# A change to a kernel

A Trainium2 kernel in raw Bass. Each change is traced through the code before it is run; then its result is given, and at the end why.

## The inputs

From the reference program:

~~~python
kernel_name = 'mk_seq_preln_d1_jaxref_r4_a0181b'
_drawn_inputs = setup_inputs
def setup_inputs(seed: int=0):
    np.random.seed(seed)
    _w = jnp.asarray
    def _L0_attn_setup():
        import jax, jax.numpy as jnp
        import numpy as np
        import math
        D_MODEL = 256
        NUM_HEADS = 16
        D_K = D_MODEL // NUM_HEADS
        THETA = 10000.0
        MAX_SEQ_LEN = 512
        B, S = (2, 512)
        def _trunc_normal(key, shape, std):
            x = jax.random.normal(key, shape, dtype=jnp.float32) * std
            return jnp.clip(x, -3.0 * std, 3.0 * std)
        def _rope(x):
            seq_len, d_k = (x.shape[-2], x.shape[-1])
            freqs = 1.0 / THETA ** (jnp.arange(0, d_k, 2, dtype=jnp.float32) / d_k)
            angles = jnp.arange(seq_len, dtype=jnp.float32)[:, None] * freqs[None, :]
            cos, sin = (jnp.cos(angles), jnp.sin(angles))
            x_even, x_odd = (x[..., 0::2], x[..., 1::2])
            x_even_rot = x_even * cos - x_odd * sin
            x_odd_rot = x_even * sin + x_odd * cos
            out = jnp.stack([x_even_rot, x_odd_rot], axis=-1)
            return out.reshape(x.shape)
        key = jax.random.key(seed)
        kx, kq, kk, kv, ko = jax.random.split(key, 5)
        std = math.sqrt(2.0 / (D_MODEL + D_MODEL))
        return {'x': jax.random.normal(kx, (B, S, D_MODEL), dtype=jnp.float32), 'Wq': _trunc_normal(kq, (D_MODEL, D_MODEL), std), 'Wk': _trunc_normal(kk, (D_MODEL, D_MODEL), std), 'Wv': _trunc_normal(kv, (D_MODEL, D_MODEL), std), 'Wo': _trunc_normal(ko, (D_MODEL, D_MODEL), std)}
    _L0_attn_in = _L0_attn_setup()
    def _L0_ffn_setup():
        import jax, jax.numpy as jnp
        import numpy as np
        B, S, D = (4, 512, 256)
        N_EXPERTS, EXPERT_SIZE = (16, 64)
        WIDTH = N_EXPERTS * EXPERT_SIZE
        key = jax.random.key(seed)
        k_x, k_w1, k_w2, k_g = jax.random.split(key, 4)
        x = jax.random.normal(k_x, (B, S, D), dtype=jnp.float32)
        w1 = jax.random.normal(k_w1, (D, WIDTH), dtype=jnp.float32) / np.sqrt(D).astype(np.float32)
        b1 = jnp.zeros((WIDTH,), dtype=jnp.float32)
        w2 = jax.random.normal(k_w2, (WIDTH, D), dtype=jnp.float32) / np.sqrt(WIDTH).astype(np.float32)
        b2 = jnp.zeros((D,), dtype=jnp.float32)
        return {'x': x, 'w1': w1, 'b1': b1, 'w2': w2, 'b2': b2}
    _L0_ffn_in = _L0_ffn_setup()
    _d = {'L0_attn_x': _L0_attn_in['x'], 'L0_attn_Wq': _L0_attn_in['Wq'], 'L0_attn_Wk': _L0_attn_in['Wk'], 'L0_attn_Wv': _L0_attn_in['Wv'], 'L0_attn_Wo': _L0_attn_in['Wo'], 'L0_ffn_w1': _L0_ffn_in['w1'], 'L0_ffn_b1': _L0_ffn_in['b1'], 'L0_ffn_w2': _L0_ffn_in['w2'], 'L0_ffn_b2': _L0_ffn_in['b2']}
    _x0 = _d['L0_attn_x']
    _d['L0_attn_x'] = jax.random.normal(jax.random.fold_in(jax.random.key(seed), 1), (4, 2048, 256), dtype=_x0.dtype)
    del _x0
    return _d
def setup_inputs(seed=0):
    import zlib
    import numpy as np
    out = dict(_drawn_inputs(seed))
    spreads = {'L0_ffn_b1': (0.0, 0.1), 'L0_ffn_b2': (0.0, 0.1)}
    factors = {}
    for name, (base, spread) in spreads.items():
        noise = np.random.default_rng([zlib.crc32(name.encode()), seed]).standard_normal(out[name].shape)
        drawn = base * np.exp(spread * noise) if base else spread * noise
        out[name] = jnp.asarray(drawn.astype(out[name].dtype))
    for name, factor in factors.items():
        out[name] = (out[name] * factor).astype(out[name].dtype)
    return out
~~~

## The kernel

This version passes the check below. Parts that the changes do not touch are left out, as marked.

~~~python
from contextlib import ExitStack
import numpy as np
import concourse.bass as bass
from concourse import mybir
ALU = mybir.AluOpType
ACT = mybir.ActivationFunctionType
AX = mybir.AxisListType
F32 = mybir.dt.float32
F16 = mybir.dt.float16
P = 128
B, S, D, H, F = 4, 2048, 256, 16, 1024
DK = D // H
CH = 512
NC = S // CH
TPC = CH // P
NCHUNK = B * NC
KD = D // P
KF = F // P
G = 4
NG = H // G
GC = G * DK
NIT = B * NG
EPS = 1e-5
SX = 64.0
SH = 16.0
SQK = SX * SX
ROLE_ROWS = 3 * DK
MAXROW = ROLE_ROWS
HROWS = 64
MROWS = 32
NP = G // 2
STEPS = [(c, kb) for c in range(NC) for kb in range(TPC * (c + 1))]
NS = len(STEPS)
CHUNK_END = [max(s for s in range(NS) if STEPS[s][0] == c) for c in range(NC)]
CHUNK_START = [min(s for s in range(NS) if STEPS[s][0] == c) for c in range(NC)]
HALF_STEP = CHUNK_END[NC // 2 - 1] + 1
PAIRS = NP * NS
NDIAG = NC * TPC
MASKED = -1e30
def is_diagonal(s):
    c, kb = STEPS[s]
    return kb >= TPC * c
def diagonals(s):
    return sum(is_diagonal(t) for t in range(s))
def terms(a_hi, a_lo, b_hi, b_lo):
    return ((a_hi, b_hi), (a_hi, b_lo), (a_lo, b_hi))
def load_m(sp, ops, qk_d, i, p):
    for j in range(G):
        rows = slice(MROWS * j, MROWS * j + DK)
        for qk, dst in ((0, ops.mq[rows, p]), (1, ops.mk[rows, p])):
            src = qk_d[bass.ds(i, 1), 0, qk, DK * j:DK * (j + 1), :].rearrange("a r t -> (a r) t")
            sp.dma_start(dst, src).then_inc(ops.m_in[p], 16)
def load_a(sp, ops, qk_d, i, p):
    for qk, roles in ((0, (0, 1, 0)), (1, (0, 0, 1))):
        for r, hl in enumerate(roles):
            for jj in range(2):
                rows = slice(HROWS * jj + DK * r, HROWS * jj + DK * (r + 1))
                dst = (ops.ak if qk else ops.aq)[rows, p]
                src = qk_d[bass.ds(i, 1), hl, qk].rearrange("a (jp jj r) t -> (a jj) r jp t", jj=2, r=DK)
                sp.dma_start(dst, src[jj]).then_inc(ops.a_in[p], 16)
def load_x(sp, ops, x, n, p):
    sp.dma_start(ops.xin[:, p], x[bass.ds(n * CH, CH), :].rearrange("(t p) d -> p t d", p=P)).then_inc(ops.x_in[p], 16)
def load_att(sp, ops, att_d, b, cc, p):
    for dst, hl in ((ops.att_hi, 0), (ops.att_lo, 1)):
        for g in range(NG):
            src = att_d[hl, bass.ds(NG * b + g, 1), :, cc * CH:(cc + 1) * CH].rearrange(
                "a (j r) t -> (a j) r t", r=2 * DK)[:, 0:DK, :]
            sp.dma_start(dst[GC * (g % 2):GC * (g % 2 + 1), p, g // 2, :], src).then_inc(ops.att_in[p], 16)
class Operands:
    def __init__(self, nc, ctx):
        self.mq = ctx.enter_context(nc.sbuf_tensor("mq", [P, 2, S], F16))
        self.mk = ctx.enter_context(nc.sbuf_tensor("mk", [P, 2, S], F16))
        self.aq = ctx.enter_context(nc.sbuf_tensor("aq", [P, 2, NP, S], F16))
        self.ak = ctx.enter_context(nc.sbuf_tensor("ak", [P, 2, NP, S], F16))
        self.ident = ctx.enter_context(nc.sbuf_tensor("ident_sb", [P, P], F32))
        self.mask = ctx.enter_context(nc.sbuf_tensor("mask_sb", [P, CH], F32))
        self.const_in = ctx.enter_context(nc.semaphore("const_in"))
        self.xin = ctx.enter_context(nc.sbuf_tensor("xin3", [P, 2, TPC, D], F32))
        self.att_hi = ctx.enter_context(nc.sbuf_tensor("att_hi", [P, 2, KD, CH], F16))
        self.att_lo = ctx.enter_context(nc.sbuf_tensor("att_lo", [P, 2, KD, CH], F16))
        self.x_in = [ctx.enter_context(nc.semaphore(f"x_in{p}")) for p in range(2)]
        self.att_in = [ctx.enter_context(nc.semaphore(f"att_in{p}")) for p in range(2)]
        self.m_in = [ctx.enter_context(nc.semaphore(f"m_in{p}")) for p in range(2)]
        self.a_in = [ctx.enter_context(nc.semaphore(f"a_in{p}")) for p in range(2)]
def stage1(nc, x, w_qkv, cos_d, sin_d, ident_d, mask_d, qk_d, v_d, ops):
    with ExitStack() as ctx:
        def sb(name, shape, dt):
            return ctx.enter_context(nc.sbuf_tensor(name, shape, dt))
        def sem(name):
            return ctx.enter_context(nc.semaphore(name))
        NW = 3 * D
# ... lines 92 to 111 left out
        ps = ctx.enter_context(nc.psum_tensor("s1_ps", [P, 8, CH], F32))
        XT_BANK, QK_BANK, V_BANK = 0, 2, 6
# ... lines 114 to 128 left out
        MANY = NC + 1
# ... lines 130 to 184 left out
        def _(pe):
            def transposes(n, p):
                pe.wait_ge(xn_done, n + 1)
                if not isinstance(n, int) or n > 0:
                    pe.wait_ge(xlo_done, n)
                for k in range(KD):
                    for t in range(TPC):
                        last = nc.tensor.transpose(ps[:, XT_BANK + k, t * P:(t + 1) * P],
                                                   xn[:, p, t, k * P:(k + 1) * P], ops.ident[:])
                last.then_inc(xt_ready, 1)
            def project_qk(n, p, g):
                pe.wait_ge(rot_read, NG * n + g + 1)
                mm = [(w, xt, k) for w, xt in terms(w_hi, w_lo, xt_hi, xt_lo) for k in range(KD)]
                for q, (w, xt, k) in enumerate(mm):
                    last = nc.tensor.matmul(ps[:, QK_BANK + g], w[:, k, 2 * GC * g:2 * GC * (g + 1)], xt[:, p, k],
                                            start=q == 0, stop=q == len(mm) - 1)
                last.then_inc(qk_ready, 1)
            def project_v(n, p):
                for pair in range(2):
                    pe.wait_ge(v_copied, 2 * n + pair + 1)
                    for t in range(2):
                        mm = [(xt, w, k) for xt, w in terms(xt_hi, xt_lo, w_hi, w_lo) for k in range(KD)]
                        for q, (xt, w, k) in enumerate(mm):
                            tt = 2 * pair + t
                            last = nc.tensor.matmul(ps[:, V_BANK + pair, t * D:(t + 1) * D],
                                                    xt[:, p, k, tt * P:(tt + 1) * P], w[:, k, 2 * D:3 * D],
                                                    start=q == 0, stop=q == len(mm) - 1)
                    last.then_inc(v_ready, 1)
            def step(n, cc, b, first, left):
                p = cc % 2
                pe.wait_ge(xlo_done, n + 1)
                project_qk(n, p, 0)
                project_qk(n, p, 1)
                if left > 1:
                    transposes(n + 1, 1 - p)
                project_qk(n, p, 2)
                project_qk(n, p, 3)
                project_v(n, p)
            pe.wait_ge(ident_in, 16)
            transposes(0, 0)
            pe.wait_ge(w_done, 1)
            steps(step, pe)
# ... lines 227 to 297 left out
        def _(pool):
            nc.gpsimd.memset(vst[:], 1.0 / SX).then_inc(v_preset, 1)
            for buffer in (ops.mq, ops.mk, ops.aq):
                nc.gpsimd.memset(buffer[:].bitcast(F32), 0.0).then_inc(ops_preset, 1)
            pool.wait_ge(trig_in, 32)
            with pool.Fori(0, B) as b:
                for cc in range(NC):
                    for g in range(NG):
                        u = NG * (NC * b + cc) + g
                        tok = slice(cc * CH, (cc + 1) * CH)
                        pool.wait_ge(rot_read, u + 1 + NG)
                        nc.gpsimd.tensor_tensor(rot_b[:, g], rot_b[:, g], sin[:, tok], ALU.mult).then_inc(rotsin_done, 1)
                        pool.wait_ge(rotsin_done, u + 1)
                        nc.gpsimd.tensor_tensor(rot_a[:, g], rot_a[:, g], rot_b[:, g], ALU.add).then_inc(rot_done, 1)
        @block.scalar
        def _(act):
# ... lines 314 to 339 left out
            def stage_v(n, pair):
                act.wait_ge(v_ready, 2 * n + pair + 1)
                act.wait_ge(v_out[pair], 16 * (n + 1))
                nc.scalar.activation(vst[:, pair, :, :, 0:DK],
                                     ps[:, V_BANK + pair].rearrange("p (t h e) -> p t h e", t=2, e=DK),
                                     ACT.Copy, scale=1.0 / SQK).then_inc(v_copied, 1)
            def step(n, cc, b, first, left):
                p = cc % 2
                if not first:
# ... lines 349 to 363 left out
            for n in range(2):
# ... lines 365 to 367 left out
                if n == 0:
                    act.wait_ge(w_in, 16)
                    nc.scalar.activation(w_hi[:], w_f[:], ACT.Copy, scale=SX).then_inc(whi_done, 1)
                    hi_xt(0, 0)
            act.wait_ge(v_preset, 1)
# ... lines 373 to 377 left out
def stage2(nc, x, qk_d, v_d, att_d, weight_ds, weights, ops):
    with ExitStack() as ctx:
        def sb(name, shape, dt):
            return ctx.enter_context(nc.sbuf_tensor(name, shape, dt))
        def sem(name):
            return ctx.enter_context(nc.semaphore(name))
        ident, mask = ops.ident, ops.mask
        mq, mk, aq, ak, m_in, a_in = ops.mq, ops.mk, ops.aq, ops.ak, ops.m_in, ops.a_in
        v = sb("s2_v", [P, 2, S // P, G, 2 * DK], F32)
        part = sb("s2_part", [P, 2, G, 8, NC], F32)
        qmax = sb("s2_qmax", [P, 2, G * 8], F32)
        nrow = sb("s2_nrow", [G * 8, 2, P], F16)
        prob = sb("s2_prob", [P, 2, G, CH], F32)
# ... lines 391 to 398 left out
        ps = ctx.enter_context(nc.psum_tensor("s2_ps", [P, 8, CH], F32))
        M_BANK, NM, S_BANK, SB, O_BANK = 0, 2, 4, 3, 7
        A_DMAS = 2 * 3 * 2
        part_preset = sem("s2_part_preset")
        v_in = [sem(f"s2_v_in{p}") for p in range(2)]
        m_ready, m_read = sem("s2_m_ready"), sem("s2_m_read")
# ... lines 405 to 408 left out
        s_ready, p_done, mask_done = sem("s2_s_ready"), sem("s2_p_done"), sem("s2_mask_done")
        pv_done, o_copied = sem("s2_pv_done"), sem("s2_o_copied")
# ... lines 411 to 413 left out
        M_BEFORE, M_ITER = PAIRS + 1, PAIRS + 2
        ROWS2_STEP, ROWS1_STEP = CHUNK_START[1] + 1, HALF_STEP + 1
        TURN_STEP = [CHUNK_START[2] + 2, CHUNK_START[2] + 5, CHUNK_START[3] + 3, CHUNK_START[1] + 1]
        BACK, SPLIT = 2, 4
        LATE = NC - 1
        ST = G * NS
        def m_use(i, s, pair):
            return M_BEFORE + i * M_ITER + NP * s + pair + (s > ROWS2_STEP) + (s > ROWS1_STEP)
        def rows_use(i, half):
            s = (ROWS1_STEP, ROWS2_STEP)[half]
            return M_BEFORE + i * M_ITER + NP * (s + 1) + (half == 0)
        assert 2 * M_ITER % NM == 0
        def bank_of(p, local):
            return M_BANK + 2 * ((M_BEFORE + p * M_ITER + local) % NM)
        def m_bank(p, s, pair):
            return bank_of(p, NP * s + pair + (s > ROWS2_STEP) + (s > ROWS1_STEP))
        def rows_bank(p, half):
            s = (ROWS1_STEP, ROWS2_STEP)[half]
            return bank_of(p, NP * (s + 1) + (half == 0))
        def second_rows_use(i, last):
            return M_BEFORE + i * M_ITER if last else rows_use(i, 1)
        def second_rows_bank(p, last):
            return bank_of(p, 0) if last else rows_bank(p, 1)
        def s_bank(s, j):
            return S_BANK + (G * s + j) % SB
        def read_before(i, s, j):
            u = G * s + j
            last_in_bank = u - SB if u >= SB else max(t for t in range(ST) if t % SB == u) - ST
            return ST * i + last_in_bank + 1
        def qtile(s):
            c, kb = STEPS[s]
            if is_diagonal(s):
                return TPC * (c + 1) - 1 - (kb - TPC * c), c
            return TPC * c + kb // c, kb % c
        block = ctx.enter_context(nc.Block())
        @block.sync
        def _(sp):
# ... lines 451 to 453 left out
            def rows(i, p, half, use):
                sp.wait_ge(m_read, NM + use + 1)
                for j in range(G):
                    row = HROWS * (j % 2) + MAXROW
                    sp.dma_start(aq[row:row + 1, p, j // 2, half * S // 2:(half + 1) * S // 2],
                                 nrow[8 * j:8 * j + 8, half, :]).then_inc(rows_in[half], 16)
            def store(i, c):
                sp.wait_ge(ylo_done, NC * i + c + 1 + 2)
                for hl, src in ((1, y_lo), (0, y_hi)):
                    dst = att_d[hl, bass.ds(i, 1), :, c * CH:(c + 1) * CH].rearrange("a p t -> (a p) t")
                    sp.dma_start(dst, src[:, c % 2]).then_inc(y_out[c % 2], 16)
            def iteration(i, p, first=False, last=False, load2=True):
                if load2:
                    sp.wait_ge(m_ready, M_BEFORE + i * M_ITER)
                    load_m(sp, ops, qk_d, i + 2, p)
                rows(i, p, 1, second_rows_use(i, last))
                if not first:
                    store(i - 1, NC - 1)
                if not last:
                    if not first:
                        sp.wait_ge(pv_done, NS * i + 2)
                    load_a(sp, ops, qk_d, i + 1, 1 - p)
                    load_v(i + 1, 1 - p)
                store(i, 0)
                if not last:
                    rows(i + 1, 1 - p, 0, rows_use(i, 0))
                if last:
                    for q in range(2):
                        sp.wait_ge(y_out[q], 32 * NG * NC // 2)
                    for n in range(2):
                        load_x(sp, ops, x, n, n)
                        load_att(sp, ops, att_d, 0, n, n)
                store(i, 1)
                store(i, 2)
            load_v(0, 0)
            for dst, src in zip(w_f, weight_ds):
                sp.dma_start(dst[:], src.rearrange("(k p) n -> p k n", p=P)).then_inc(w_in, 16)
            rows(0, 0, 0, M_BEFORE - 1)
            iteration(0, 0, first=True)
# ... lines 493 to 499 left out
            for p in range(2):
                sp.wait_ge(y_out[p], 16 * 2 * NIT * NC // 2)
        @block.tensor
        def _(pe):
            def max_pair(p, s, pair, use, bank):
                qt, kc = qtile(s)
                w = min(CH, (qt + 1) * P - kc * CH)
                pe.wait_ge(m_read, use + 1)
                for jj in range(2):
                    row = MROWS * (2 * pair + jj)
                    last = nc.tensor.matmul(ps[:, bank + jj, 0:w], mq[row:row + MROWS, p, qt * P:(qt + 1) * P],
                                            mk[row:row + MROWS, p, kc * CH:kc * CH + w], start=True, stop=True)
                last.then_inc(m_ready, 1)
            def max_rows(half, use, bank, qmax_count):
                pe.wait_ge(qmax_done, qmax_count)
                pe.wait_ge(m_read, use + 1)
                nc.tensor.transpose(ps[0:G * 8, bank, 0:P], qmax[:, half, :], ident[:]).then_inc(m_ready, 1)
            def score_tile(i, p, s, j):
                c, kb = STEPS[s]
                q0 = max(0, kb - TPC * c) * P
                pe.wait_ge(p_done, G + read_before(i, s, j))
                rows = slice(HROWS * (j % 2), HROWS * (j % 2 + 1))
                nc.tensor.matmul(ps[:, s_bank(s, j), q0:CH], ak[rows, p, j // 2, kb * P:(kb + 1) * P],
                                 aq[rows, p, j // 2, c * CH + q0:(c + 1) * CH], start=True, stop=True
                                 ).then_inc(s_ready, 1)
            def pv_step(i, p, s):
                c, kb = STEPS[s]
                q0 = max(0, kb - TPC * c) * P
                if kb == 0:
                    pe.wait_ge(o_copied, NC * i + c)
                if is_diagonal(s):
                    pe.wait_ge(mask_done, G * (NDIAG * i + diagonals(s) + 1))
                else:
                    pe.wait_ge(p_done, ST * i + G * s + G + G)
                for j in range(G):
                    last = nc.tensor.matmul(ps[32 * j:32 * j + 32, O_BANK, q0:CH], v[:, p, kb, j, :],
                                            prob[:, s % 2, j, q0:CH], start=kb == 0, stop=kb == TPC * (c + 1) - 1)
                last.then_inc(pv_done, 1)
            def iteration(i, p, use, first=False, last=False):
                pe.wait_ge(a_in[p], A_DMAS * 16 * (use + 1))
                pe.wait_ge(v_in[p], 16 * (use + 1))
                pe.wait_ge(rows_in[0], 16 * G * (i + 1))
                for s in range(NS):
                    if s == HALF_STEP:
                        pe.wait_ge(rows_in[1], 16 * G * (i + 1))
                    if not last:
                        if s == 0:
                            pe.wait_ge(m_in[1 - p], 128 * (use + (1 if p else 0) + 1))
                        max_pair(1 - p, s, 0, m_use(i, s, 0), m_bank(p, s, 0))
                    for j in range(SB):
                        score_tile(i, p, s, j)
                    if s > 0:
                        pv_step(i, p, s - 1)
                    elif not first:
                        pv_step(i - 1, 1 - p, NS - 1)
                    score_tile(i, p, s, G - 1)
                    if not last:
                        max_pair(1 - p, s, 1, m_use(i, s, 1), m_bank(p, s, 1))
                    if s == ROWS2_STEP:
                        max_rows(1, second_rows_use(i, last), second_rows_bank(p, last),
                                 2 * i + 2)
                    if s == ROWS1_STEP and not last:
                        max_rows(0, rows_use(i, 0), rows_bank(p, 0), 2 * i + 3)
            pe.wait_ge(m_in[0], 128)
            for s in range(NS):
                for pair in range(NP):
                    use = NP * s + pair + (s > ROWS1_STEP)
                    max_pair(0, s, pair, use, M_BANK + 2 * (use % NM))
                if s == ROWS1_STEP:
                    use = NP * (s + 1)
                    max_rows(0, use, M_BANK + 2 * (use % NM), 1)
            iteration(0, 0, 0, first=True)
# ... lines 572 to 575 left out
            pv_step(NIT - 1, 1, NS - 1)
        @block.vector
        def _(dve):
            def max_of_pair(s, pair, use, bank):
                qt, kc = qtile(s)
                w = min(CH, (qt + 1) * P - kc * CH)
                dve.wait_ge(m_ready, use + 1)
                if kc < qt // TPC:
                    nc.vector.tensor_reduce(part[:, qt // 8, 2 * pair:2 * pair + 2, qt % 8, kc], ps[:, bank:bank + 2, 0:w],
                                            AX.X, ALU.max).then_inc(m_read, 1)
                    return
                for jj in range(2):
                    dve.sem_inc(masking, 1)
                    last = nc.vector.tensor_tensor_reduce(
                        out=ps[:, bank + jj, 0:w], in0=ps[:, bank + jj, 0:w], in1=mask[:, CH - w:CH], scale=1.0,
                        scalar=MASKED, op0=ALU.add, op1=ALU.max,
                        accum_out=part[:, qt // 8, 2 * pair + jj, qt % 8, kc:kc + 1])
                last.then_inc(m_read, 1)
            def max_of_half(half, read):
                dve.wait_ge(m_read, read)
                nc.vector.tensor_reduce(qmax[:, half, :], part[:, half].rearrange("p j q k -> p (j q) k"), AX.X, ALU.max
                                        ).then_inc(qmax_done, 1)
            def rows_out(i, half, use, bank):
                dve.wait_ge(m_ready, use + 1)
                dve.wait_ge(rows_in[half], 16 * G * i)
                nc.vector.tensor_scalar(nrow[:, half, :], ps[0:G * 8, bank, 0:P], -1.0 / SQK, None, ALU.mult
                                        ).then_inc(m_read, 1)
            def turn(i, c):
                dve.wait_ge(o_copied, NC * i + c + 1)
                nc.vector.transpose(ot[:, c % 2].rearrange("p b r -> p (b r)"), o_sb[:, c % 2]).then_inc(ot_done, 1)
            def invert_sums(i, c):
                dve.wait_ge(ot_done, NC * i + c + 1)
                nc.vector.reciprocal(rsum[:, c % 2, :], ot[:, c % 2, :, DK]).then_inc(rsum_done, 1)
            def turn_back(i, c):
                dve.wait_ge(yt_done, NC * i + c + 1)
                nc.vector.transpose(y_sb[:, c % 2], yt[:, c % 2].rearrange("p b r -> p (b r)")).then_inc(y_done, 1)
            def iteration(i, p, first=False, last=False):
                for s in range(NS):
                    for pair in range(NP):
                        if not last:
                            max_of_pair(s, pair, m_use(i, s, pair), m_bank(p, s, pair))
                        if pair == 0:
                            for c in range(NC):
                                if s == TURN_STEP[c] + 1 and not (first and c == LATE):
                                    invert_sums(i - (c == LATE), c)
                    if s == ROWS2_STEP - 1:
                        max_of_half(1, NM + M_BEFORE + i * M_ITER)
                    if s == ROWS2_STEP:
                        rows_out(i, 1, second_rows_use(i, last), second_rows_bank(p, last))
                    if s == HALF_STEP and not last:
                        max_of_half(0, NM + m_use(i, HALF_STEP, 0))
                    if s == ROWS1_STEP and not last:
                        rows_out(i + 1, 0, rows_use(i, 0), rows_bank(p, 0))
                    for c in range(NC):
                        if first and c == LATE:
                            continue
                        if s == TURN_STEP[c]:
                            turn(i - (c == LATE), c)
                        if s == TURN_STEP[c] + BACK:
                            turn_back(i - (c == LATE), c)
            dve.sem_inc(m_read, NM)
            nc.vector.memset(part[:], -3e38).then_inc(part_preset, 1)
            dve.wait_ge(ops.const_in, 16)
            dve.wait_ge(part_preset, 1)
            for s in range(NS):
                for pair in range(NP):
                    use = NP * s + pair + (s > ROWS1_STEP)
                    max_of_pair(s, pair, use, M_BANK + 2 * (use % NM))
                if s == HALF_STEP:
                    max_of_half(0, NM + NP * HALF_STEP)
                if s == ROWS1_STEP:
                    use = NP * (s + 1)
                    rows_out(0, 0, use, M_BANK + 2 * (use % NM))
            iteration(0, 0, first=True)
            for u in range(NIT // 2 - 1):
                iteration(2 * u + 1, 1)
                iteration(2 * u + 2, 0)
            iteration(NIT - 1, 1, last=True)
# ... lines 654 to 657 left out
        def _(act):
            def copy_o(i, c):
                act.wait_ge(pv_done, NS * i + CHUNK_END[c] + 1 + 2)
                act.wait_ge(ylo_done, NC * i + c + 1)
                nc.scalar.copy(o_sb[:, c % 2], ps[:, O_BANK]).then_inc(o_copied, 1)
            def y_split(i, c):
                act.wait_ge(y_done, NC * i + c + 1)
                act.wait_ge(y_out[c % 2], 32 * (2 * i + c // 2))
                nc.scalar.copy(y_hi[:, c % 2], y_sb[:, c % 2]).then_inc(yhi_done, 1)
            def iteration(i, first=False):
                for s in range(NS):
                    c, kb = STEPS[s]
                    q0 = max(0, kb - TPC * c) * P
                    act.wait_ge(pv_done, NS * i + s + 1)
                    for j in range(G):
                        act.wait_ge(s_ready, ST * i + G * s + j + 1)
                        nc.scalar.activation(prob[:, s % 2, j, q0:CH], ps[:, s_bank(s, j), q0:CH], ACT.Exp,
                                             scale=1.0 / (SQK * DK ** 0.5)).then_inc(p_done, 1)
                    if s == 0 and not first:
                        copy_o(i - 1, NC - 1)
                    for cc in range(NC):
                        if cc != LATE and s == CHUNK_END[cc] + 1:
                            copy_o(i, cc)
                        if s == TURN_STEP[cc] + SPLIT and not (first and cc == LATE):
                            y_split(i - (cc == LATE), cc)
            act.sem_inc(p_done, G)
            iteration(0, first=True)
            for u in range(NIT // 2 - 1):
                iteration(2 * u + 1)
                iteration(2 * u + 2)
            iteration(NIT - 1)
            copy_o(NIT - 1, NC - 1)
            y_split(NIT - 1, NC - 1)
        @block.gpsimd
        def _(pool):
            pool.sem_inc(pv_done, 2)
            pool.sem_inc(ylo_done, 2)
            def mask_step(i, s):
                c, kb = STEPS[s]
                q0 = (kb - TPC * c) * P
                for j in range(G):
                    block = prob[:, s % 2, j, q0:q0 + P]
                    pool.wait_ge(p_done, ST * i + G * s + j + 1 + G)
                    pool.sem_inc(selecting, 1)
                    nc.gpsimd.affine_select(out=block, in_=block, compare_op=ALU.is_ge, fill=0.0, base=0,
                                            pattern=[[1, P]], channel_multiplier=-1).then_inc(mask_done, 1)
            def divide(i, c):
                pool.wait_ge(rsum_done, NC * i + c + 1)
                nc.gpsimd.tensor_tensor(yt[:, c % 2], ot[:, c % 2],
                                        rsum[:, c % 2, :].unsqueeze(2).to_broadcast([P, CH // 32, 32]), ALU.mult
                                        ).then_inc(yt_done, 1)
            def y_split(i, c):
                pool.wait_ge(yhi_done, NC * i + c + 1)
                nc.gpsimd.tensor_tensor(y_lo[:, c % 2], y_sb[:, c % 2], y_hi[:, c % 2], ALU.subtract).then_inc(ylo_done, 1)
            def iteration(i, first=False):
                for s in range(NS):
                    if is_diagonal(s):
                        mask_step(i, s)
                    for c in range(NC):
                        if first and c == LATE:
                            continue
                        if s == TURN_STEP[c] + 1:
                            divide(i - (c == LATE), c)
                        if s == TURN_STEP[c] + SPLIT:
                            y_split(i - (c == LATE), c)
            pool.wait_ge(w_in, 16 * len(w_f))
            for q, (f, (hi, lo)) in enumerate(zip(w_f, weights)):
                flat = "p k n -> p (k n)"
                f, hi, lo = f[:].rearrange(flat), hi[:].rearrange(flat), lo[:].rearrange(flat)
                nc.gpsimd.tensor_scalar(f, f, SX, None, ALU.mult).then_inc(w_scaled, 1)
                pool.wait_ge(w_scaled, q + 1)
                nc.gpsimd.tensor_copy(hi, f).then_inc(whi_done, 1)
                pool.wait_ge(whi_done, q + 1)
                nc.gpsimd.tensor_tensor(lo, f, hi, ALU.subtract).then_inc(w_done, 1)
            iteration(0, first=True)
            for i in range(1, NIT):
                iteration(i)
            divide(NIT - 1, NC - 1)
            y_split(NIT - 1, NC - 1)
def stage3(nc, x, att_d, weights, b1, b2, out, ops):
    with ExitStack() as ctx:
        def sb(name, shape, dt):
            return ctx.enter_context(nc.sbuf_tensor(name, shape, dt))
        def sem(name):
            return ctx.enter_context(nc.semaphore(name))
# ... lines 743 to 747 left out
        ident, xin, att_hi, att_lo, x_in, att_in = ops.ident, ops.xin, ops.att_hi, ops.att_lo, ops.x_in, ops.att_in
# ... lines 749 to 759 left out
        ps = ctx.enter_context(nc.psum_tensor("s3_ps", [P, 8, CH], F32))
        A_BANK, XT_BANK, H_BANK, Y_BANK = 0, 2, 4, 6
# ... lines 762 to 769 left out
        NPAIR = NCHUNK // 2
        block = ctx.enter_context(nc.Block())
        @block.sync
        def _(sp):
            def step(b, cc, last):
                n, p = NC * b + cc, cc % 2
                if not (last and cc >= NC - 2):
                    sp.wait_ge(x2_done, 2 * (n + 1) + 2)
                    load_x(sp, ops, x, n + 2, p)
                    if cc + 2 < NC:
                        load_att(sp, ops, att_d, b, cc + 2, p)
                    else:
                        load_att(sp, ops, att_d, b + 1, cc + 2 - NC, p)
                for pair in range(2):
                    sp.wait_ge(y_done, 2 * n + pair + 1 + 2)
                    sp.dma_start(out[bass.ds(n * CH + pair * 2 * P, 2 * P), :].rearrange("(t p) d -> p t d", p=P),
                                 y[:, p, 2 * pair:2 * pair + 2]).then_inc(y_out[p], 16)
            sp.dma_start(b1_in[:], b1).then_inc(w_in, 16)
            sp.dma_start(b2_all[:], b2.rearrange("(a d) -> a d", a=1).to_broadcast([P, D])).then_inc(w_in, 16)
            with sp.Fori(0, B - 1) as b:
                for cc in range(NC):
                    step(b, cc, False)
            for cc in range(NC):
                step(B - 1, cc, True)
            for p in range(2):
                sp.wait_ge(y_out[p], 32 * (NPAIR + 1))
# ... lines 796 to 929 left out
        def _(act):
            def std_of(n, p):
                act.wait_ge(mv_done, n + 1)
                nc.scalar.activation(std[:, p, :], mv[:, p, :, 1], ACT.Sqrt, bias=eps[:], scale=1.0 / SX ** 2
                                     ).then_inc(std_done, 1)
            def hi_xt(n, p):
                act.wait_ge(xt_ready, n + 1)
                for k in range(KD):
                    last = nc.scalar.copy(xt_hi[:, p, k], ps[:, XT_BANK + k])
                last.then_inc(xhi_done, 1)
            def relu(n, f):
                act.wait_ge(h_ready, KF * n + f + 1)
                act.wait_ge(hlo_done, KF * n + f + 1)
                nc.scalar.activation(h_f[:, f % 2], ps[:, H_BANK + f % 2], ACT.Relu, bias=b1_s[:, f:f + 1],
                                     scale=SH / SQK).then_inc(h_done, 1)
            def step(n, p, last=False):
                for f in range(KF):
                    relu(n, f)
                if not last:
                    std_of(n + 1, 1 - p)
                    hi_xt(n + 1, 1 - p)
            act.sem_inc(h_done, 2)
            act.wait_ge(preset, 2)
            std_of(0, 0)
            hi_xt(0, 0)
            with act.Fori(0, NPAIR - 1) as u:
                step(2 * u, 0)
                step(2 * u + 1, 1)
            step(NCHUNK - 2, 0)
            step(NCHUNK - 1, 1, last=True)
        @block.gpsimd
        def _(pool):
            def add_b2(n, p):
                pool.wait_ge(x2_done, 2 * (n + 1) + 2)
                if not isinstance(n, int) or n > 1:
                    pool.wait_ge(y_done, 2 * n)
                for t in range(TPC):
                    last = nc.gpsimd.tensor_tensor(x2b[:, p, t], x2[:, p, t], b2_all[:], ALU.add)
                last.then_inc(x2b_done, 1)
            pool.wait_ge(w_in, 32)
            add_b2(0, 0)
            add_b2(1, 1)
            with pool.Fori(1, NPAIR) as u:
                add_b2(2 * u, 0)
                add_b2(2 * u + 1, 1)
def layer(nc, x, wqkv, wo, w1, b1, w2, b2, cos_d, sin_d, ident_d, mask_d, out):
    qk_d = nc.dram_tensor("qk_scratch", (NIT, 2, 2, GC, S), F16, kind="Internal").ap()
    v_d = nc.dram_tensor("v_scratch", (P, S // P, NIT, G * 2 * DK), F32, kind="Internal").ap()
    att_d = nc.dram_tensor("att_scratch", (2, NIT, P, S), F16, kind="Internal").ap()
    with ExitStack() as ctx:
        weights = [[ctx.enter_context(nc.sbuf_tensor(f"{name}_{part}", [P, k, n], F16)) for part in ("hi", "lo")]
# ... lines 981 to 993 left out
    mask = np.concatenate([np.zeros((P, CH - P)), np.where(r[None, :] > r[:, None], MASKED, 0.0)], axis=1)
    return {"cos": cos, "sin": sin, "ident": np.eye(P, dtype=np.float32), "mask": mask.astype(np.float32)}
def kernel(L0_attn_x, L0_attn_Wq, L0_attn_Wk, L0_attn_Wv, L0_attn_Wo, L0_ffn_w1, L0_ffn_b1, L0_ffn_w2, L0_ffn_b2):
# ... lines 997 to 999 left out
    cols = []
# ... lines 1001 to 1012 left out
    args = [nc.dram_tensor(name, a.shape, mybir.dt.from_np(a.dtype), kind="ExternalInput").ap()
            for name, a in arrays.items()]
    out = nc.dram_tensor("out", (B * S, D), F32, kind="ExternalOutput").ap()
# ... lines 1016 to 1019 left out
~~~

## The check

Each version is built for the chip and then run in the instruction-level simulator with its race detector on. The run must end, and the outputs must be finite and agree with the reference within bounds. A version can fail by a data race, a semaphore race, a deadlock, NaN or inf, wrong values, a read of memory that it has not written, or a refusal by the build. The simulator fills memory that was never written with NaN and refuses most reads of bytes that still belong to an earlier tile.

## Change 1, to the kernel above

~~~diff
--- before.py
+++ after.py
@@ -27,14 +27,13 @@
 ROLE_ROWS = 3 * DK
 MAXROW = ROLE_ROWS
 HROWS = 64
-MROWS = 32
 NP = G // 2
 STEPS = [(c, kb) for c in range(NC) for kb in range(TPC * (c + 1))]
 NS = len(STEPS)
 CHUNK_END = [max(s for s in range(NS) if STEPS[s][0] == c) for c in range(NC)]
 CHUNK_START = [min(s for s in range(NS) if STEPS[s][0] == c) for c in range(NC)]
 HALF_STEP = CHUNK_END[NC // 2 - 1] + 1
-PAIRS = NP * NS
+UNITS = G * NS
 NDIAG = NC * TPC
 MASKED = -1e30
 def is_diagonal(s):
@@ -46,8 +45,8 @@
     return ((a_hi, b_hi), (a_hi, b_lo), (a_lo, b_hi))
 def load_m(sp, ops, qk_d, i, p):
     for j in range(G):
-        rows = slice(MROWS * j, MROWS * j + DK)
-        for qk, dst in ((0, ops.mq[rows, p]), (1, ops.mk[rows, p])):
+        rows = slice(HROWS * (j % 2), HROWS * (j % 2) + DK)
+        for qk, dst in ((0, ops.mq[rows, p, j // 2]), (1, ops.mk[rows, p, j // 2])):
             src = qk_d[bass.ds(i, 1), 0, qk, DK * j:DK * (j + 1), :].rearrange("a r t -> (a r) t")
             sp.dma_start(dst, src).then_inc(ops.m_in[p], 16)
 def load_a(sp, ops, qk_d, i, p):
@@ -68,8 +67,8 @@
             sp.dma_start(dst[GC * (g % 2):GC * (g % 2 + 1), p, g // 2, :], src).then_inc(ops.att_in[p], 16)
 class Operands:
     def __init__(self, nc, ctx):
-        self.mq = ctx.enter_context(nc.sbuf_tensor("mq", [P, 2, S], F16))
-        self.mk = ctx.enter_context(nc.sbuf_tensor("mk", [P, 2, S], F16))
+        self.mq = ctx.enter_context(nc.sbuf_tensor("mq", [P, 2, NP, S], F16))
+        self.mk = ctx.enter_context(nc.sbuf_tensor("mk", [P, 2, NP, S], F16))
         self.aq = ctx.enter_context(nc.sbuf_tensor("aq", [P, 2, NP, S], F16))
         self.ak = ctx.enter_context(nc.sbuf_tensor("ak", [P, 2, NP, S], F16))
         self.ident = ctx.enter_context(nc.sbuf_tensor("ident_sb", [P, P], F32))
@@ -397,7 +396,7 @@
         y_lo = sb("s2_y_lo", [P, 2, CH], F16)
         w_f = [sb(f"s2_w{q}_f", hi.shape, F32) for q, (hi, lo) in enumerate(weights)]
         ps = ctx.enter_context(nc.psum_tensor("s2_ps", [P, 8, CH], F32))
-        M_BANK, NM, S_BANK, SB, O_BANK = 0, 2, 4, 3, 7
+        M_BANK, NM, S_BANK, SB, O_BANK = 0, 4, 4, 3, 7
         A_DMAS = 2 * 3 * 2
         part_preset = sem("s2_part_preset")
         v_in = [sem(f"s2_v_in{p}") for p in range(2)]
@@ -411,29 +410,26 @@
         ot_done, rsum_done, yt_done = sem("s2_ot_done"), sem("s2_rsum_done"), sem("s2_yt_done")
         y_done, yhi_done, ylo_done = sem("s2_y_done"), sem("s2_yhi_done"), sem("s2_ylo_done")
         y_out = [sem(f"s2_y_out{p}") for p in range(2)]
-        M_BEFORE, M_ITER = PAIRS + 1, PAIRS + 2
+        ROWS_TILES = 2
+        M_BEFORE, M_ITER = UNITS + ROWS_TILES, UNITS + 2 * ROWS_TILES
         ROWS2_STEP, ROWS1_STEP = CHUNK_START[1] + 1, HALF_STEP + 1
         TURN_STEP = [CHUNK_START[2] + 2, CHUNK_START[2] + 5, CHUNK_START[3] + 3, CHUNK_START[1] + 1]
         BACK, SPLIT = 2, 4
         LATE = NC - 1
         ST = G * NS
-        def m_use(i, s, pair):
-            return M_BEFORE + i * M_ITER + NP * s + pair + (s > ROWS2_STEP) + (s > ROWS1_STEP)
+        def rows_before(s):
+            return ROWS_TILES * ((s > ROWS2_STEP) + (s > ROWS1_STEP))
+        def m_use(i, s, j):
+            return M_BEFORE + i * M_ITER + G * s + j + rows_before(s)
         def rows_use(i, half):
             s = (ROWS1_STEP, ROWS2_STEP)[half]
-            return M_BEFORE + i * M_ITER + NP * (s + 1) + (half == 0)
-        assert 2 * M_ITER % NM == 0
-        def bank_of(p, local):
-            return M_BANK + 2 * ((M_BEFORE + p * M_ITER + local) % NM)
-        def m_bank(p, s, pair):
-            return bank_of(p, NP * s + pair + (s > ROWS2_STEP) + (s > ROWS1_STEP))
-        def rows_bank(p, half):
-            s = (ROWS1_STEP, ROWS2_STEP)[half]
-            return bank_of(p, NP * (s + 1) + (half == 0))
+            return M_BEFORE + i * M_ITER + G * (s + 1) + ROWS_TILES * (half == 0)
         def second_rows_use(i, last):
             return M_BEFORE + i * M_ITER if last else rows_use(i, 1)
-        def second_rows_bank(p, last):
-            return bank_of(p, 0) if last else rows_bank(p, 1)
+        def first_use(s, j):
+            return G * s + j + ROWS_TILES * (s > ROWS1_STEP)
+        def bank_of(use):
+            return M_BANK + use % NM
         def s_bank(s, j):
             return S_BANK + (G * s + j) % SB
         def read_before(i, s, j):
@@ -452,7 +448,7 @@
                 sp.dma_start(v[:, p].rearrange("p k j e -> p k (j e)"),
                              v_d[:, :, bass.ds(i, 1), :].rearrange("p k a n -> p k (a n)")).then_inc(v_in[p], 16)
             def rows(i, p, half, use):
-                sp.wait_ge(m_read, NM + use + 1)
+                sp.wait_ge(m_read, NM + use + ROWS_TILES)
                 for j in range(G):
                     row = HROWS * (j % 2) + MAXROW
                     sp.dma_start(aq[row:row + 1, p, j // 2, half * S // 2:(half + 1) * S // 2],
@@ -501,19 +497,22 @@
                 sp.wait_ge(y_out[p], 16 * 2 * NIT * NC // 2)
         @block.tensor
         def _(pe):
-            def max_pair(p, s, pair, use, bank):
+            def max_pair(p, s, pair, use):
                 qt, kc = qtile(s)
                 w = min(CH, (qt + 1) * P - kc * CH)
-                pe.wait_ge(m_read, use + 1)
                 for jj in range(2):
-                    row = MROWS * (2 * pair + jj)
-                    last = nc.tensor.matmul(ps[:, bank + jj, 0:w], mq[row:row + MROWS, p, qt * P:(qt + 1) * P],
-                                            mk[row:row + MROWS, p, kc * CH:kc * CH + w], start=True, stop=True)
-                last.then_inc(m_ready, 1)
-            def max_rows(half, use, bank, qmax_count):
+                    rows = slice(HROWS * jj, HROWS * (jj + 1))
+                    if is_diagonal(s):
+                        pe.wait_ge(m_read, use + jj + 1)
+                    elif jj == 0:
+                        pe.wait_ge(m_read, use + 2)
+                    nc.tensor.matmul(ps[:, bank_of(use + jj), 0:w], mq[rows, p, pair, qt * P:(qt + 1) * P],
+                                     mk[rows, p, pair, kc * CH:kc * CH + w], start=True, stop=True).then_inc(m_ready, 1)
+            def max_rows(half, use, qmax_count):
                 pe.wait_ge(qmax_done, qmax_count)
-                pe.wait_ge(m_read, use + 1)
-                nc.tensor.transpose(ps[0:G * 8, bank, 0:P], qmax[:, half, :], ident[:]).then_inc(m_ready, 1)
+                pe.wait_ge(m_read, use + ROWS_TILES)
+                nc.tensor.transpose(ps[0:G * 8, bank_of(use), 0:P], qmax[:, half, :], ident[:]
+                                    ).then_inc(m_ready, ROWS_TILES)
             def score_tile(i, p, s, j):
                 c, kb = STEPS[s]
                 q0 = max(0, kb - TPC * c) * P
@@ -522,84 +521,92 @@
                 nc.tensor.matmul(ps[:, s_bank(s, j), q0:CH], ak[rows, p, j // 2, kb * P:(kb + 1) * P],
                                  aq[rows, p, j // 2, c * CH + q0:(c + 1) * CH], start=True, stop=True
                                  ).then_inc(s_ready, 1)
-            def pv_step(i, p, s):
+            def pv_step(i, p, s, part):
                 c, kb = STEPS[s]
                 q0 = max(0, kb - TPC * c) * P
-                if kb == 0:
-                    pe.wait_ge(o_copied, NC * i + c)
-                if is_diagonal(s):
-                    pe.wait_ge(mask_done, G * (NDIAG * i + diagonals(s) + 1))
-                else:
-                    pe.wait_ge(p_done, ST * i + G * s + G + G)
+                half = (CH - q0) // 2
+                if part == 0:
+                    if kb == 0:
+                        pe.wait_ge(o_copied, NC * i + c)
+                    if is_diagonal(s):
+                        pe.wait_ge(mask_done, G * (NDIAG * i + diagonals(s) + 1))
+                    else:
+                        pe.wait_ge(p_done, ST * i + G * s + G + G)
+                cols = slice(q0 + half * part, q0 + half * (part + 1))
                 for j in range(G):
-                    last = nc.tensor.matmul(ps[32 * j:32 * j + 32, O_BANK, q0:CH], v[:, p, kb, j, :],
-                                            prob[:, s % 2, j, q0:CH], start=kb == 0, stop=kb == TPC * (c + 1) - 1)
-                last.then_inc(pv_done, 1)
-            def iteration(i, p, use, first=False, last=False):
+                    last = nc.tensor.matmul(ps[32 * j:32 * j + 32, O_BANK, cols], v[:, p, kb, j, :],
+                                            prob[:, s % 2, j, cols], start=kb == 0 and part == 0,
+                                            stop=kb == TPC * (c + 1) - 1 and part == 1)
+                if part == 1:
+                    last.then_inc(pv_done, 1)
+            def value_step(i, p, s, part):
+                if s > 0:
+                    pv_step(i, p, s - 1, part)
+                elif i > 0:
+                    pv_step(i - 1, 1 - p, NS - 1, part)
+            def iteration(i, p, use, last=False):
                 pe.wait_ge(a_in[p], A_DMAS * 16 * (use + 1))
                 pe.wait_ge(v_in[p], 16 * (use + 1))
                 pe.wait_ge(rows_in[0], 16 * G * (i + 1))
                 for s in range(NS):
                     if s == HALF_STEP:
                         pe.wait_ge(rows_in[1], 16 * G * (i + 1))
+                    score_tile(i, p, s, 0)
+                    score_tile(i, p, s, 1)
                     if not last:
                         if s == 0:
                             pe.wait_ge(m_in[1 - p], 128 * (use + (1 if p else 0) + 1))
-                        max_pair(1 - p, s, 0, m_use(i, s, 0), m_bank(p, s, 0))
-                    for j in range(SB):
-                        score_tile(i, p, s, j)
-                    if s > 0:
-                        pv_step(i, p, s - 1)
-                    elif not first:
-                        pv_step(i - 1, 1 - p, NS - 1)
-                    score_tile(i, p, s, G - 1)
+                        max_pair(1 - p, s, 0, m_use(i, s, 0))
+                    score_tile(i, p, s, 2)
+                    value_step(i, p, s, 0)
+                    score_tile(i, p, s, 3)
                     if not last:
-                        max_pair(1 - p, s, 1, m_use(i, s, 1), m_bank(p, s, 1))
+                        max_pair(1 - p, s, 1, m_use(i, s, 2))
+                    value_step(i, p, s, 1)
                     if s == ROWS2_STEP:
-                        max_rows(1, second_rows_use(i, last), second_rows_bank(p, last),
-                                 2 * i + 2)
+                        max_rows(1, second_rows_use(i, last), 2 * i + 2)
                     if s == ROWS1_STEP and not last:
-                        max_rows(0, rows_use(i, 0), rows_bank(p, 0), 2 * i + 3)
+                        max_rows(0, rows_use(i, 0), 2 * i + 3)
             pe.wait_ge(m_in[0], 128)
             for s in range(NS):
                 for pair in range(NP):
-                    use = NP * s + pair + (s > ROWS1_STEP)
-                    max_pair(0, s, pair, use, M_BANK + 2 * (use % NM))
+                    max_pair(0, s, pair, first_use(s, 2 * pair))
                 if s == ROWS1_STEP:
-                    use = NP * (s + 1)
-                    max_rows(0, use, M_BANK + 2 * (use % NM), 1)
-            iteration(0, 0, 0, first=True)
+                    max_rows(0, G * (s + 1), 1)
+            iteration(0, 0, 0)
             for u in range(NIT // 2 - 1):
                 iteration(2 * u + 1, 1, u)
                 iteration(2 * u + 2, 0, u + 1)
             iteration(NIT - 1, 1, NIT // 2 - 1, last=True)
-            pv_step(NIT - 1, 1, NS - 1)
+            pv_step(NIT - 1, 1, NS - 1, 0)
+            pv_step(NIT - 1, 1, NS - 1, 1)
         @block.vector
         def _(dve):
-            def max_of_pair(s, pair, use, bank):
+            def max_of_step(s, pair, use):
                 qt, kc = qtile(s)
                 w = min(CH, (qt + 1) * P - kc * CH)
-                dve.wait_ge(m_ready, use + 1)
-                if kc < qt // TPC:
-                    nc.vector.tensor_reduce(part[:, qt // 8, 2 * pair:2 * pair + 2, qt % 8, kc], ps[:, bank:bank + 2, 0:w],
-                                            AX.X, ALU.max).then_inc(m_read, 1)
+                if not is_diagonal(s):
+                    dve.wait_ge(m_ready, use + 2)
+                    nc.vector.tensor_reduce(part[:, qt // 8, 2 * pair:2 * pair + 2, qt % 8, kc],
+                                            ps[:, bank_of(use):bank_of(use) + 2, 0:w], AX.X, ALU.max).then_inc(m_read, 2)
                     return
                 for jj in range(2):
+                    bank = bank_of(use + jj)
+                    dve.wait_ge(m_ready, use + jj + 1)
                     dve.sem_inc(masking, 1)
-                    last = nc.vector.tensor_tensor_reduce(
-                        out=ps[:, bank + jj, 0:w], in0=ps[:, bank + jj, 0:w], in1=mask[:, CH - w:CH], scale=1.0,
+                    nc.vector.tensor_tensor_reduce(
+                        out=ps[:, bank, 0:w], in0=ps[:, bank, 0:w], in1=mask[:, CH - w:CH], scale=1.0,
                         scalar=MASKED, op0=ALU.add, op1=ALU.max,
-                        accum_out=part[:, qt // 8, 2 * pair + jj, qt % 8, kc:kc + 1])
-                last.then_inc(m_read, 1)
+                        accum_out=part[:, qt // 8, 2 * pair + jj, qt % 8, kc:kc + 1]).then_inc(m_read, 1)
             def max_of_half(half, read):
                 dve.wait_ge(m_read, read)
                 nc.vector.tensor_reduce(qmax[:, half, :], part[:, half].rearrange("p j q k -> p (j q) k"), AX.X, ALU.max
                                         ).then_inc(qmax_done, 1)
-            def rows_out(i, half, use, bank):
-                dve.wait_ge(m_ready, use + 1)
+            def rows_out(i, half, use):
+                dve.wait_ge(m_ready, use + ROWS_TILES)
                 dve.wait_ge(rows_in[half], 16 * G * i)
-                nc.vector.tensor_scalar(nrow[:, half, :], ps[0:G * 8, bank, 0:P], -1.0 / SQK, None, ALU.mult
-                                        ).then_inc(m_read, 1)
+                nc.vector.tensor_scalar(nrow[:, half, :], ps[0:G * 8, bank_of(use), 0:P], -1.0 / SQK, None, ALU.mult
+                                        ).then_inc(m_read, ROWS_TILES)
             def turn(i, c):
                 dve.wait_ge(o_copied, NC * i + c + 1)
                 nc.vector.transpose(ot[:, c % 2].rearrange("p b r -> p (b r)"), o_sb[:, c % 2]).then_inc(ot_done, 1)
@@ -609,11 +616,11 @@
             def turn_back(i, c):
                 dve.wait_ge(yt_done, NC * i + c + 1)
                 nc.vector.transpose(y_sb[:, c % 2], yt[:, c % 2].rearrange("p b r -> p (b r)")).then_inc(y_done, 1)
-            def iteration(i, p, first=False, last=False):
+            def iteration(i, first=False, last=False):
                 for s in range(NS):
                     for pair in range(NP):
                         if not last:
-                            max_of_pair(s, pair, m_use(i, s, pair), m_bank(p, s, pair))
+                            max_of_step(s, pair, m_use(i, s, 2 * pair))
                         if pair == 0:
                             for c in range(NC):
                                 if s == TURN_STEP[c] + 1 and not (first and c == LATE):
@@ -621,11 +628,11 @@
                     if s == ROWS2_STEP - 1:
                         max_of_half(1, NM + M_BEFORE + i * M_ITER)
                     if s == ROWS2_STEP:
-                        rows_out(i, 1, second_rows_use(i, last), second_rows_bank(p, last))
+                        rows_out(i, 1, second_rows_use(i, last))
                     if s == HALF_STEP and not last:
                         max_of_half(0, NM + m_use(i, HALF_STEP, 0))
                     if s == ROWS1_STEP and not last:
-                        rows_out(i + 1, 0, rows_use(i, 0), rows_bank(p, 0))
+                        rows_out(i + 1, 0, rows_use(i, 0))
                     for c in range(NC):
                         if first and c == LATE:
                             continue
@@ -639,18 +646,13 @@
             dve.wait_ge(part_preset, 1)
             for s in range(NS):
                 for pair in range(NP):
-                    use = NP * s + pair + (s > ROWS1_STEP)
-                    max_of_pair(s, pair, use, M_BANK + 2 * (use % NM))
+                    max_of_step(s, pair, first_use(s, 2 * pair))
                 if s == HALF_STEP:
-                    max_of_half(0, NM + NP * HALF_STEP)
+                    max_of_half(0, NM + G * HALF_STEP)
                 if s == ROWS1_STEP:
-                    use = NP * (s + 1)
-                    rows_out(0, 0, use, M_BANK + 2 * (use % NM))
-            iteration(0, 0, first=True)
-            for u in range(NIT // 2 - 1):
-                iteration(2 * u + 1, 1)
-                iteration(2 * u + 2, 0)
-            iteration(NIT - 1, 1, last=True)
+                    rows_out(0, 0, G * (s + 1))
+            for i in range(NIT):
+                iteration(i, first=i == 0, last=i == NIT - 1)
             turn(NIT - 1, LATE)
             invert_sums(NIT - 1, LATE)
             turn_back(NIT - 1, LATE)
~~~

### Trace

1. The diff, in order:
   - Constants: `MROWS` goes, and `PAIRS` becomes `UNITS = G * NS`.
   - `load_m`: head j now lands at row 64*(j%2), plane j//2. `mq` and `mk` become [P, 2, NP, S].
   - `NM` goes from 2 pairs to 4 single banks. The use numbering is rewritten, with `ROWS_TILES = 2`, `rows_before`, `first_use` and `bank_of`.
   - SP `rows`: new wait on `m_read`.
   - PE: `max_pair` and `max_rows` get new waits and increments. `pv_step` is split into two column halves of O_BANK, and the order within a step changes.
   - DVE: `max_of_step`, `rows_out`, the `max_of_half` counts, and the loop over i.

2. Operands. `mq[rows, p, j // 2]` is [16, 2048], the same shape as the DRAM source. There are still 4*2 = 8 DMAs, 128 counts, which matches `m_in ... 128 * (...)`. The matmul now reads 64 rows, of which only 16 are loaded. Are rows 16..63 and 80..127 ever written? Pool runs `memset(buffer[:].bitcast(F32), 0.0)` over `ops.mq` and `ops.mk` whole, both planes included, with one increment per buffer as before. The wait on `ops_preset` is in lines left out. The contraction adds zeros only.

3. Space. `mq` and `mk` grow by 8 KiB each per partition. Shared operands: 4*16 + 0.5 + 2 + 8 + 4 + 4 = 82.5 KiB. Weight hi/lo parts: about 18 KiB. Stage 2: v 16, prob 16, `w_f` 18, and about 22 for the rest, some of it inferred from shapes. The sum is near 173 KiB against about 208. Stage 1's total cannot be formed from the printed lines; it has over 100 KiB left for its own tensors.

4. Use numbers. NS = 4+8+12+16 = 40 and UNITS = 160, so M_BEFORE = 162 and M_ITER = 164. The prologue issues 160 units plus one rows tile counted as 2, giving 162. An iteration issues 160 + 2*2 = 164. ROWS2_STEP = 5, HALF_STEP = 12, ROWS1_STEP = 13. For i = 0: `m_use(0,5,3)` = 185, `rows_use(0,1)` = 162+24 = 186, and `m_use(0,6,0)` = 162+24+2 = 188. Then `m_use(0,13,3)` = 219, `rows_use(0,0)` = 162+56+2 = 220, and `m_use(0,14,0)` = 222. The final unit is `m_use(0,39,3)` = 325, and iteration 1 starts at 326. The sequence is contiguous. In the last iteration the second rows use is 162+15*164 = 2622, with no max unit before it.

5. Banks. Does `bank_of(use):bank_of(use) + 2` ever begin at bank 3 or at an odd bank? Every term (4s, 2*pair, 2*..., 162, 164i) is even, so the base is 0 or 2. Max banks are 0..3, scores 4..6, O is 7. A jj = 0 unit (row tile 0) always gets an even bank and a jj = 1 unit (row tile 64) an odd one, so two row tiles do not write one max bank together.

6. Ring credits. `dve.sem_inc(m_read, NM)` gives 4. Unit u needs unit u-4 read, hence `m_read >= u+1`. Diagonal steps wait `use + jj + 1`, which is exact. A non-diagonal pair waits `use + 2` before the first matmul and so covers both banks. With u = 4 on diagonal step 1, the wait is 5 = 4 + one read. DVE increments once per unit on diagonals and by 2 on the paired reduce, so the totals agree. A rows tile waits `use + 2`, raises `m_ready` by 2 and is paid back by 2. `rows_out` waits `use + 2`, exactly the count after that transpose. Each semaphore has one compute engine raising it in program order, so no other increment can satisfy a wait.

7. Increments of 2 on a compute instruction are new. The Trainium skill's overview says compute semaphores increment by 1, stated beside DMA's 16. No printed builder check refuses 2, and no wait depends on an intermediate value. This stays a small open risk of refusal.

8. Other consumers of these counts. SP `rows` waits 4 + use + 2, reached when `rows_out` completes, so `nrow` is written before its DMA. SP `load_m(i + 2, p)` waits `m_ready >= 162 + 164i`, so every matmul on group i's `mq[p]` is done. `max_of_half(0, NM + m_use(i, 12, 0))` requires all reads through step 11. The prologue form is 4 + 48, with no rows tile yet. `max_of_half(1, ...)` at step 4 requires all of the previous pass. Each is an explicit wait on DVE's own semaphore, needed for its read after write. `qmax_done` counts 1, 2i+2, 2i+3 remain.

9. Split value matmul. Part 1 at kb == 0 has `start=False`: does it add to the previous chunk's columns? By the Trainium skill's PSUM page, a starting matmul clears the written bits of the whole 2 KiB bank on the quadrants it writes. For each j, part 0 covers partitions 32j..32j+31, columns 0:256, with start. Its clear includes columns 256:512, so part 1 overwrites there. Between the parts only score and max tiles are issued, into banks 0..6. At kb == 0, q0 is 0 for every chunk. On diagonals the widths 512, 384, 256, 128 halve to 256, 192, 128, 64, with no column lost. Had part 1 also started, part 0's bits would have been cleared; it does not. The stop flag has no effect on the data.

10. Ordering of the halves. The waits on `o_copied`, `mask_done` and `p_done` stand at part 0, and part 1 follows on the same queue. `pv_done` rises once, on part 1's last matmul. Matmuls complete in program order, so it covers both halves for `copy_o`, for reuse of prob, and for SP's `load_v` and `load_a`. At s == 0, `i > 0` replaces `not first`. The tail calls both parts, so 16*40 increments arise as before.

11. Could the new PE order deadlock? Score (s,3) needs exp (s,0), which needs `pv_done` through step s-2; that was raised in PE step s-1. Part 0 of pv s-1 needs the exps or masks of s-1, whose scores were all issued. `copy_o` for chunk 0 at s = 4 comes after the exps of step 4 and needs pv step 3, finished in PE step 4. PE's next `o_copied` wait is in step 5, after scores needing only step-4 exps. DVE's turn at step 5 needs the ACT copy at s = 0, hence PE step 0 part 1. The max pair ahead of that needs only earlier DVE reads. At PE's step-5 `max_rows`, `qmax_done` comes from DVE step 4, whose inputs are already issued. No cycle forms.

12. DVE's plain loop gives the same first and last flags. `pv_step`'s parameter `part` shadows the tensor name only inside PE code, which does not use that tensor. No removed name appears in printed remaining code.

13. Weighing: the riskiest new access is part 1's non-starting write at kb == 0, closed by `start=kb == 0 and part == 0` with the bank-wide clear. The residual risks are the increment of 2 and unseen stage 1 space. The printed lines point to a pass.

Verdict before the run: it passes the check (chance of passing: 86 in 100).

### Result

The version deadlocked.

~~~text
DeadlockException: Deadlock detected!
simulate(): machine quiescent with 9 timeline(s) still parked — deadlock:
  Core 0: SP waits for DVE, DVE waits for PE, PE waits for SP.
  The program has branches, so an instruction said to be still to come may never run.
  Core 0: SP is stuck at I-2763 (DMACopy, kernel.py:454): s2_m_read (Sem148) is 166 and must be >= 167. DVE I-35659 (ISA, kernel.py:597) would add 1, but comes 2 instructions after I-19245, where DVE is stuck; 1710 more instructions would add to it.
  Core 0: DVE is stuck at I-19245 (EventSemaphore, just before kernel.py:597): s2_m_ready (Sem147) is 162 and must be >= 163. PE I-3758 (Matmult, kernel.py:509) would add 1, but comes 4 instructions after I-3752, where PE is stuck; 2430 more instructions would add to it.
  Core 0: PE is stuck at I-3752 (EventSemaphore, just before kernel.py:521): s2_rows_in0 (Sem156) is 0 and must be >= 64. SP I-2763 (DMACopy, kernel.py:454) would add 16, but SP is stuck at it; 63 more instructions would add to it.
  Core 0: ACT is stuck at I-24108 (Activation, kernel.py:676): s2_s_ready (Sem158) is 0 and must be >= 1. PE I-3753 (Matmult, kernel.py:521) would add 1, but comes 1 instruction after I-3752, where PE is stuck; 2559 more instructions would add to it.
  Core 0: PL is stuck at I-30271 (EventSemaphore, just 
~~~

## Trying a fix

The SP line shows `s2_m_read` at 166 against a demand of 167. The vector engine starts it at `NM` = 4, and the prologue returns 160 units plus one rows tile of 2, so 166 is its full total. SP's opening call is `rows(0, 0, 0, M_BEFORE - 1)`. Change 1 made the wait in `rows` `NM + use + ROWS_TILES`, here 4 + 161 + 2 = 167, and left the caller's `- 1` from the one-count tile. The 167th count needs iteration 0's first max unit, PE needs `s2_rows_in0` at 64 first, and SP alone raises that. The PL line is cut. A repair must ask for no more than 166 here. The helper's formula is right for `rows_use` and `second_rows_use`, which name a tile's first count, so the caller must change. No other printed caller keeps a one-count offset.

~~~diff
--- before.py
+++ after.py
@@ -485,5 +485,5 @@
             for dst, src in zip(w_f, weight_ds):
                 sp.dma_start(dst[:], src.rearrange("(k p) n -> p k n", p=P)).then_inc(w_in, 16)
-            rows(0, 0, 0, M_BEFORE - 1)
+            rows(0, 0, 0, M_BEFORE - ROWS_TILES)
             iteration(0, 0, first=True)
             for i in range(1, NIT - 3, 2):
~~~

The wait becomes 4 + 160 + 2 = 166, which the prologue reaches without iteration 0. The rows tile was read at prologue step 13, so `nrow` is complete, and every later increment depends on the rows that SP then copies. Later calls, such as 4 + 186 + 2 = 192, match their `rows_out`. The patch takes no space. What remains is a fault hidden behind the early stop, in the split value matmul or the bank ring; the recount finds none. Chance of passing: 88 in 100.

The patched version passed the check.

The run confirms that asking for 166 lets the program finish and pass; the patched version was not run on a chip. It cures the fault and gives up no part of the change. The wait still covers the whole prologue, more than `nrow` needs.

## Why change 1 failed

A wait must not ask for more than its producer can give before it depends on the waiter. That rule comes from the code: the head of PE's `iteration` waits for the rows that SP copies. Before the change the same call asked for 2 + 80 + 1 = 83, exactly the prologue's total of 2 + 81. A chip would hang too, as the Trainium skill's page on debugging hangs names unsatisfiable waits as a cause.

The trace in hindsight. Step 8 went wrong. It took "SP `rows` waits 4 + use + 2, reached when `rows_out` completes" as true for every caller, without putting a number in for `use`. The unchanged first call passes 161, while the prologue's tile is issued with `max_rows(0, G * (s + 1), 1)`, use 56. Step 4 had already found M_BEFORE = 162 and the prologue total, so the shortfall was one addition away. The other callers pass `second_rows_use` and `rows_use`, which match their PE and DVE counterparts.

Step 11's "No cycle forms" covered the PE, ACT and DVE order but left out SP and the `rows_in` wait at the head of an iteration, where the cycle closes. Step 13 was wrong in turn: SP's first wait belonged among its residual risks, and the printed lines pointed to a deadlock.

Step 7's doubt over increments of 2 did not cause this: the patched version keeps `then_inc(m_read, 2)` and `then_inc(m_ready, ROWS_TILES)`. That simulator pass does not settle how a chip treats them.

To carry over. When a change renumbers a semaphore's counts or widens a helper's wait, substitute numbers at every call of that helper, unchanged calls included. Compare each wait with the most its producer can reach before it depends on the waiter.
